# A change to a kernel

A Trainium2 kernel in raw Bass. Each change is traced through the code before it is run; then its result is given, and at the end why.

## The inputs

From the reference program:

~~~python
kernel_name = 'mk_prb_d1_jaxref_r8_3bb996'
_drawn_inputs = setup_inputs
def setup_inputs(seed: int=0):
    np.random.seed(seed)
    _w = jnp.asarray
    def _L0_attn_setup():
        import jax, jax.numpy as jnp
        import numpy as np
        H = 8
        LN_EPS = 1e-05
        key = jax.random.key(seed)
        ks = jax.random.split(key, 4)
        B, S, D = (4, 256, 128)
        x = jax.random.normal(ks[0], (B, S, D), dtype=jnp.float32)
        sc = 1.0 / np.sqrt(D)
        Wq = jax.random.normal(ks[1], (D, D), dtype=jnp.float32) * sc
        Wk = jax.random.normal(ks[2], (D, D), dtype=jnp.float32) * sc
        Wv = jax.random.normal(ks[3], (D, D * H), dtype=jnp.float32) * sc
        return {'x': x, 'Wq': Wq, 'bq': jnp.zeros((D,), jnp.float32), 'Wk': Wk, 'bk': jnp.zeros((D,), jnp.float32), 'Wv': Wv, 'bv': jnp.zeros((D * H,), jnp.float32), 'gamma': jnp.ones((D,), jnp.float32), 'beta': jnp.zeros((D,), jnp.float32)}
    _L0_attn_in = _L0_attn_setup()
    def _L0_ffn_setup():
        import jax, jax.numpy as jnp
        import numpy as np
        key = jax.random.key(seed)
        k_x, k_W, k_b, k_ids, k_w = jax.random.split(key, 5)
        N_ADAPTERS, D_OUT, D_IN = (32, 128, 128)
        B, S = (2, 256)
        K = 8
        x = jax.random.normal(k_x, (B, S, D_IN), dtype=jnp.float32)
        W = jax.random.normal(k_W, (N_ADAPTERS, D_OUT, D_IN), dtype=jnp.float32)
        b = jax.random.normal(k_b, (N_ADAPTERS, D_OUT), dtype=jnp.float32)
        ids = jax.random.randint(k_ids, (K,), 0, N_ADAPTERS, dtype=jnp.int64)
        weights = jax.random.uniform(k_w, (K,), dtype=jnp.float32)
        return {'x': x, 'W': W, 'b': b, 'ids': ids, 'weights': weights}
    _L0_ffn_in = _L0_ffn_setup()
    _d = {'L0_attn_x': _L0_attn_in['x'], 'L0_attn_Wq': _L0_attn_in['Wq'], 'L0_attn_bq': _L0_attn_in['bq'], 'L0_attn_Wk': _L0_attn_in['Wk'], 'L0_attn_bk': _L0_attn_in['bk'], 'L0_attn_Wv': _L0_attn_in['Wv'], 'L0_attn_bv': _L0_attn_in['bv'], 'L0_attn_gamma': _L0_attn_in['gamma'], 'L0_attn_beta': _L0_attn_in['beta'], 'L0_ffn_W': _L0_ffn_in['W'], 'L0_ffn_b': _L0_ffn_in['b'], 'L0_ffn_ids': _L0_ffn_in['ids'], 'L0_ffn_weights': _L0_ffn_in['weights']}
    _x0 = _d['L0_attn_x']
    _d['L0_attn_x'] = jax.random.normal(jax.random.fold_in(jax.random.key(seed), 1), (16, 256, 128), dtype=_x0.dtype)
    del _x0
    return _d
def setup_inputs(seed=0):
    import zlib
    import numpy as np
    out = dict(_drawn_inputs(seed))
    spreads = {'L0_attn_bq': (0.0, 0.8),
     'L0_attn_bk': (0.0, 0.8),
     'L0_attn_bv': (0.0, 0.493),
     'L0_attn_gamma': (1.0, 0.6),
     'L0_attn_beta': (0.0, 0.546)}
    factors = {}
    for name, (base, spread) in spreads.items():
        noise = np.random.default_rng([zlib.crc32(name.encode()), seed]).standard_normal(out[name].shape)
        drawn = base * np.exp(spread * noise) if base else spread * noise
        out[name] = jnp.asarray(drawn.astype(out[name].dtype))
    for name, factor in factors.items():
        out[name] = (out[name] * factor).astype(out[name].dtype)
    return out
~~~

## The kernel

This version passes the check below.

~~~python
from contextlib import ExitStack
import concourse.bass as bass
from concourse import mybir
F32 = mybir.dt.float32
BF16 = mybir.dt.bfloat16
I32 = mybir.dt.int32
ALU = mybir.AluOpType
ACT = mybir.ActivationFunctionType
AX = mybir.AxisListType
P = 128
EPS = 1e-5
LEAD_PROJ, LEAD_VALUES = 5, 2
LEAD_SCORES = 14
STACKS, SCRATCHES, TOKENS, VALUES = 5, 8, 8, 6
EARLY_Z, EARLY_SPLIT = 4, 3
def build(nc, x, Wq, bq, Wk, bk, Wv, bv, gamma, beta, W, b, ids, weights, out):
    B, S, D = x.shape
    HG = Wv.shape[1]
    H = HG // D
    DK = D // H
    G = D // H
    K = ids.shape[0]
    N_AD = W.shape[0]
    TT = S // P
    NT = B * TT
    C = D // G
    A = S // C
    STACK = 6 * DK
    ROWS = STACK + 2
    HALF = H // 2
    SCALE = float(DK) ** -0.5
    assert D == P and A == 32 and G * C == D and HALF * A == P
    scratch = nc.dram_tensor("parts_dram", (SCRATCHES, 6, P * S), BF16, kind="Internal").ap()
    x_tiles = x.rearrange("b (t p) d -> p (b t) d", p=P)
    out_tiles = out.rearrange("b (t p) d -> p (b t) d", p=P)
    with ExitStack() as ctx:
        def sb(name, shape, dt=F32):
            return ctx.enter_context(nc.sbuf_tensor(name, shape, dt))
        def ps(name, shape, dt=F32):
            return ctx.enter_context(nc.psum_tensor(name, shape, dt))
        def sem(name):
            return ctx.enter_context(nc.semaphore(name))
        x_flat = sb("x_flat", [P, NT * D])
        x_sb = x_flat[:, :].rearrange("p (n d) -> p n d", d=D)
        wq_sb, wk_sb = sb("wq_sb", [P, D]), sb("wk_sb", [P, D])
        wq_ord, wk_ord = sb("wq_ord", [P, D]), sb("wk_ord", [P, D])
        wqg, wkg = sb("wqg", [P, D]), sb("wkg", [P, D])
        wv_sb = sb("wv_sb", [P, HG])
        bv_sb = sb("bv_sb", [H * G, H])
        wsel = sb("wsel", [P, K, D])
        bsel = sb("bsel", [K, D])
        ids_sb, ids_col = sb("ids_sb", [1, K], I32), sb("ids_col", [K, 1], I32)
        mix_all = sb("mix_all", [P, K])
        mix_col = sb("mix_col", [K, 1])
        mix_rows = sb("mix_rows", [K, P])
        gamma_col, beta_col = sb("gamma_col", [P, 1]), sb("beta_col", [P, 1])
        bq_col, bk_col = sb("bq_col", [P, 1]), sb("bk_col", [P, 1])
        bias_qk = sb("bias_qk", [P, 2])
        ones = sb("ones", [P, P])
        warm = sb("warm", [P, 2])
        zeros = sb("zeros", [P, S])
        ident = sb("ident", [P, P])
        ident_bf = sb("ident_bf", [P, P], BF16)
        mix_ident = sb("mix_ident", [P, K, P])
        beta_bc = sb("beta_bc", [P, P])
        wv_sum = sb("wv_sum", [P, H * G])
        bv_sum, bv_diag = sb("bv_sum", [H * G, 1]), sb("bv_diag", [H * G, P])
        wv_four, wv_two = sb("wv_four", [P, H * G, H // 2]), sb("wv_two", [P, H * G, H // 4])
        w_vy = sb("w_vy", [P, 2 * D])
        adapter_bias, value_bias = sb("adapter_bias", [P, D]), sb("value_bias", [P, TT, G])
        out_bias = sb("out_bias", [P, TT, D])
        bn = sb("bn", [P, NT, 6])
        mean_var = sb("mean_var", [P, NT * 2])
        var_in, std0, rstd0 = sb("var_in", [P, 2, NT]), sb("std0", [P, 2, NT]), sb("rstd0", [P, 2, NT])
        std, rstd = sb("std", [P, 2, NT]), sb("rstd", [P, 2, NT])
        ratio = sb("ratio", [P, NT])
        z = sb("z", [P, 4, TT, D])
        zt_sb = sb("zt_sb", [P, TOKENS, S])
        qk32 = sb("qk32", [P, 2, 2, S])
        rest = sb("rest", [P, 2, 2, S])
        parts = sb("parts", [P, 2, 6, S], BF16)
        stack = sb("stack", [ROWS, STACKS, 2, H, S], BF16)
        nmax = sb("nmax", [P, 2, H * TT])
        nmax_high, nmax_low = sb("nmax_high", [H * TT, 2, P], BF16), sb("nmax_low", [H * TT, 2, P], BF16)
        probs = sb("probs", [P, H, TT, S])
        values = sb("values", [P, VALUES, TT, H, 2 * G])
        adapters = sb("adapters", [P, VALUES, TT, D])
        att = sb("att", [P, 2, TT, C, 2 * G])
        rden = sb("rden", [P, 2, TT, C])
        normed = sb("normed", [P, 2, TT, D])
        summed = sb("summed", [P, 2, TT, D])
        result = sb("result", [P, 2, TT, D])
        max_ps = [ps(f"max_ps{i}", [P, TT, S]) for i in range(2)]
        exp_ps = [ps(f"exp_ps{i}", [P, TT, S]) for i in range(2)]
        out_ps = ps("out_ps", [P, 2 * S])
        zt_ps = ps("zt_ps", [P, 2 * S])
        qk_ps = ps("qk_ps", [P, 2, S])
        vy_ps = ps("vy_ps", [P, TT, 2 * D])
        nmax_ps = zt_ps[0:H * TT, S:S + P]
        bias_ps = exp_ps[0][:, 0, 0:2]
        vbias_ps = exp_ps[0][:, 0, P:2 * P]
        abias_ps = exp_ps[0][:, 1, 0:P]
        adapt_ps = exp_ps[1][:, 0, 0:P]
        x_loaded = [sem(f"x_loaded{i}") for i in range(4)]
        ids_loaded, qk_loaded, wv_loaded = sem("ids_loaded"), sem("qk_loaded"), sem("wv_loaded")
        bias_loaded, bv_loaded = sem("bias_loaded"), sem("bv_loaded")
        mix_loaded, adapters_loaded, abias_loaded = sem("mix_loaded"), sem("adapters_loaded"), sem("abias_loaded")
        ones_ready, ident_ready = sem("ones_ready"), sem("ident_ready")
        pool_setup, ones_rows, dve_setup = sem("pool_setup"), sem("ones_rows"), sem("dve_setup")
        var_ready, std_ready, rstd_ready = sem("var_ready"), sem("std_ready"), sem("rstd_ready")
        wqk_ready, bias_ready = sem("wqk_ready"), sem("bias_ready")
        wv_summed = sem("wv_summed")
        bias_in_psum, vbias_ready, mix_ready = sem("bias_in_psum"), sem("vbias_ready"), sem("mix_ready")
        mixed_in_psum, mixed_in_sbuf = sem("mixed_in_psum"), sem("mixed_in_sbuf")
        value_weights_ready, out_bias_ready = sem("value_weights_ready"), sem("out_bias_ready")
        z_early, z_late = sem("z_early"), sem("z_late")
        zt_in_psum, zt_in_sbuf = sem("zt_in_psum"), sem("zt_in_sbuf")
        qk_in_psum, qk_in_sbuf = sem("qk_in_psum"), sem("qk_in_sbuf")
        split_early, split_late, parts_stored = sem("split_early"), sem("split_late"), sem("parts_stored")
        stack_loaded = [sem(f"stack_loaded{i}") for i in range(STACKS)]
        rows_loaded = [sem(f"rows_loaded{i}") for i in range(STACKS)]
        max_scores, max_done = sem("max_scores"), sem("max_done")
        nmax_in_psum, high_ready, low_ready = sem("nmax_in_psum"), sem("high_ready"), sem("low_ready")
        exp_scores, exp_done, out_in_psum = sem("exp_scores"), sem("exp_done"), sem("out_in_psum")
        vy_in_psum, values_ready, adapters_ready = sem("vy_in_psum"), sem("values_ready"), sem("adapters_ready")
        att_ready, rden_ready, normed_ready = sem("att_ready"), sem("rden_ready"), sem("normed_ready")
        summed_ready, result_ready = sem("summed_ready"), sem("result_ready")
        stored = [sem(f"stored{i}") for i in range(2)]
        def release(engine, semaphore, value):
            if value > 0:
                engine.wait_ge(semaphore, value)
        def z_done(engine, n):
            if n < EARLY_Z:
                engine.wait_ge(z_early, TT * (n + 1))
            else:
                engine.wait_ge(z_late, TT * (n + 1 - EARLY_Z))
        def split_done(engine, n, step):
            if n < 0:
                return
            if n < EARLY_SPLIT:
                engine.wait_ge(split_early, 3 * n + step)
            else:
                engine.wait_ge(split_late, 3 * (n - EARLY_SPLIT) + step)
        def rows_done(engine, n):
            if n >= 0:
                engine.wait_ge(rows_loaded[n % STACKS], 32 * (n // STACKS + 1))
        STATS = [(0, TT), (TT, 4 * TT), (4 * TT, 8 * TT), (8 * TT, NT)]
        LOADS = 3
        def load_adapters(engine, lo, hi):
            engine.wait_ge(ids_loaded, 32)
            for k in range(lo, hi):
                which = engine.value_load(ids_sb[0:1, k:k + 1], min_val=0, max_val=N_AD - 1)
                engine.dma_start(wsel[:, k, :], W[bass.ds(which, 1)].rearrange("n o i -> o (n i)"))\
                      .then_inc(adapters_loaded, 16)
        block = ctx.enter_context(nc.Block())
        @block.sync
        def _(sp):
            sp.dma_start(x_sb[:, 0:TT, :], x_tiles[:, 0:TT, :]).then_inc(x_loaded[0], 16)
            sp.dma_start(gamma_col[:, :], gamma.rearrange("(p a) -> p a", a=1)).then_inc(qk_loaded, 16)
            sp.dma_start(wq_sb[:, :], Wq).then_inc(qk_loaded, 16)
            sp.dma_start(wk_sb[:, :], Wk).then_inc(qk_loaded, 16)
            sp.dma_start(beta_col[:, :], beta.rearrange("(p a) -> p a", a=1)).then_inc(bias_loaded, 16)
            with nc.allow_non_contiguous_dma(reason="two vectors of 128 numbers, reordered"):
                for bias, col in ((bq, bq_col), (bk, bk_col)):
                    sp.dma_start(col[:, :], bias.rearrange("(h k a) -> k h a", k=DK, a=1)).then_inc(bias_loaded, 16)
            lo, hi = STATS[1]
            sp.dma_start(x_sb[:, lo:hi, :], x_tiles[:, lo:hi, :]).then_inc(x_loaded[1], 16)
            sp.dma_start(wv_sb[:, :], Wv).then_inc(wv_loaded, 16)
            def write_parts(n):
                if n >= B:
                    return
                if n >= SCRATCHES:
                    m = n - SCRATCHES
                    sp.wait_ge(stack_loaded[m % STACKS], 16 * LOADS * (m // STACKS + 1))
                split_done(sp, n, 3)
                sp.dma_start(scratch[n % SCRATCHES].rearrange("r (p s) -> p r s", p=P), parts[:, n % 2, :, :])\
                  .then_inc(parts_stored, 16)
            def read_stack(n):
                if n >= B:
                    return
                s = n % STACKS
                release(sp, exp_scores, (n - STACKS + 1) * H)
                sp.wait_ge(parts_stored, 16 * (n + 1))
                row = 0
                for count in (3, 2, 1):
                    sp.dma_start(
                        stack[row:row + count * DK, s, :, :, :].rearrange("r a h s -> r a (h s)"),
                        scratch[n % SCRATCHES, 3 - count:3 + count, :]
                        .rearrange("(a r) (k n) -> (r k) a n", a=2, k=DK)).then_inc(stack_loaded[s], 16)
                    row += count * DK
            def write_rows(n):
                if 0 <= n < B:
                    s = n % STACKS
                    sp.wait_ge(high_ready, n + 1)
                    sp.dma_start(stack[STACK:STACK + 1, s, 0, :, :].rearrange("r h s -> r (h s)"),
                                 nmax_high[:, n % 2, :]).then_inc(rows_loaded[s], 16)
                    sp.wait_ge(low_ready, n + 1)
                    sp.dma_start(stack[STACK + 1:ROWS, s, 0, :, :].rearrange("r h s -> r (h s)"),
                                 nmax_low[:, n % 2, :]).then_inc(rows_loaded[s], 16)
            def store(n):
                if 0 <= n:
                    sp.wait_ge(result_ready, n + 1)
                    sp.dma_start(out_tiles[:, n * TT:(n + 1) * TT, :], result[:, n % 2, :, :])\
                      .then_inc(stored[n % 2], 16)
            load_adapters(sp, 0, 5)
            write_parts(0)
            load_adapters(sp, 5, K)
            read_stack(0)
            lo, hi = STATS[2]
            sp.dma_start(x_sb[:, lo:hi, :], x_tiles[:, lo:hi, :]).then_inc(x_loaded[2], 16)
            write_parts(1)
            lo, hi = STATS[3]
            sp.dma_start(x_sb[:, lo:hi, :], x_tiles[:, lo:hi, :]).then_inc(x_loaded[3], 16)
            for n in range(2, LEAD_PROJ - 2):
                read_stack(n - 1)
                write_parts(n)
            for i in range(-2, B + 1):
                read_stack(i + LEAD_PROJ - 1)
                store(i - 1)
                write_rows(i + 1)
                write_parts(i + LEAD_PROJ)
            for q in stored:
                sp.wait_ge(q, 16 * B // 2)
        @block.gpsimd
        def _(pool):
            pool.memset(ident[:, :], 0.0).then_inc(pool_setup, 1)
            pool.memset(zeros[:, :], 0.0).then_inc(pool_setup, 1)
            pool.wait_ge(pool_setup, 2)
            pool.affine_select(out=ident[:, :], in_=ident[:, :], compare_op=ALU.not_equal, fill=1.0, base=0,
                               pattern=[[-1, P]], channel_multiplier=1).then_inc(ident_ready, 1)
            pool.wait_ge(ident_ready, 1)
            pool.tensor_copy(ident_bf[:, :], ident[:, :]).then_inc(ident_ready, 1)
            pool.wait_ge(qk_loaded, 48)
            for w, ordered in ((wq_sb, wq_ord), (wk_sb, wk_ord)):
                pool.tensor_copy(ordered[:, :].rearrange("p (k h) -> p k h", k=DK),
                                 w[:, :].rearrange("p (h k) -> p k h", k=DK)).then_inc(wqk_ready, 1)
            pool.memset(values[:, :, :, :, G:2 * G], 1.0).then_inc(pool_setup, 1)
            pool.wait_ge(ids_loaded, 32)
            pool.indirect_dma_start(bsel[:, :], None, b, bass.IndirectOffsetOnAxis(ap=ids_col[:, 0:1], axis=0))\
                .then_inc(abias_loaded, 16)
            def slot_ones(s):
                if s:
                    pool.wait_ge(ones_rows, s)
                pool.memset(stack[STACK:ROWS, s, 1, :, :].rearrange("r h s -> r (h s)").bitcast(F32),
                            1.0 + 0.0019378662109375).then_inc(ones_rows, 1)
            pool.wait_ge(pool_setup, 3)
            slot_ones(0)
            slot_ones(1)
            pool.wait_ge(ones_rows, 2)
            pool.wait_ge(wv_loaded, 16)
            summand = wv_sb[:, :].rearrange("p (n j) -> p n j", j=H)
            for done, total in enumerate((wv_four[:, :, :], wv_two[:, :, :],
                                          wv_sum[:, :].rearrange("p (n a) -> p n a", a=1))):
                half = total.shape[2]
                if done:
                    pool.wait_ge(wv_summed, done)
                pool.tensor_tensor(total, summand[:, :, 0:half], summand[:, :, half:2 * half], ALU.add)\
                    .then_inc(wv_summed, 1)
                summand = total
            pool.wait_ge(wv_summed, 3)
            for s in range(2, STACKS):
                slot_ones(s)
            pool.wait_ge(ones_rows, STACKS)
            def normalize(n):
                if EARLY_Z <= n < B:
                    pool.wait_ge(rstd_ready, 2 if n * TT < STATS[2][0] else 3 if n * TT < STATS[3][0] else 4)
                    release(pool, zt_in_psum, n - 3)
                    for t in range(TT):
                        tile = n * TT + t
                        pool.tensor_scalar(z[:, n % 4, t, :], x_sb[:, tile, :], mean_var[:, tile * 2:tile * 2 + 1],
                                           rstd[:, 1, tile:tile + 1], ALU.subtract, ALU.mult).then_inc(z_late, 1)
            def split(n):
                if EARLY_SPLIT <= n < B:
                    done = 3 * (n - EARLY_SPLIT)
                    qk_n, rest_n = qk32[:, n % 2, :, :], rest[:, n % 2, :, :]
                    low, middle, high = parts[:, n % 2, 0:6:5, :], parts[:, n % 2, 1:5:3, :], parts[:, n % 2, 2:4, :]
                    pool.wait_ge(qk_in_sbuf, 2 * n + 2)
                    split_done(pool, n - 2, 3)
                    pool.tensor_tensor(rest_n, qk_n, high, ALU.subtract).then_inc(split_late, 1)
                    pool.wait_ge(split_late, done + 1)
                    pool.tensor_copy(middle, rest_n).then_inc(split_late, 1)
                    pool.wait_ge(split_late, done + 2)
                    pool.tensor_tensor(low, rest_n, middle, ALU.subtract).then_inc(split_late, 1)
            def divide(n):
                if 0 <= n < B:
                    pool.wait_ge(rden_ready, n + 1)
                    pool.tensor_tensor(
                        normed[:, n % 2, :, :].rearrange("p t (c g) -> p (t c) g", g=G),
                        att[:, n % 2, :, :, 0:G].rearrange("p t c g -> p (t c) g"),
                        rden[:, n % 2, :, :].rearrange("p t (c a) -> p (t c) a", a=1).to_broadcast([P, TT * C, G]),
                        ALU.mult).then_inc(normed_ready, 1)
                    pool.wait_ge(normed_ready, n + 1)
                    pool.wait_ge(summed_ready, n + 1)
                    release(pool, stored[n % 2], 16 * (n // 2))
                    pool.tensor_tensor(result[:, n % 2, :, :].rearrange("p t d -> p (t d)"),
                                       normed[:, n % 2, :, :].rearrange("p t d -> p (t d)"),
                                       summed[:, n % 2, :, :].rearrange("p t d -> p (t d)"), ALU.add)\
                        .then_inc(result_ready, 1)
            def add_tokens(n):
                if 0 <= n < B:
                    pool.wait_ge(adapters_ready, TT * (n + 1))
                    release(pool, result_ready, n - 1)
                    pool.tensor_tensor(summed[:, n % 2, :, :].rearrange("p t d -> p (t d)"),
                                       adapters[:, n % VALUES, :, :].rearrange("p t d -> p (t d)"),
                                       x_flat[:, n * TT * D:(n + 1) * TT * D], ALU.add).then_inc(summed_ready, 1)
            def output_bias():
                pool.wait_ge(mixed_in_sbuf, 3)
                for t in range(TT):
                    last = pool.tensor_tensor(
                        out_bias[:, t, :].rearrange("p (c g) -> p c g", g=G),
                        adapter_bias[:, :].rearrange("p (c g) -> p c g", g=G),
                        value_bias[:, t:t + 1, :].to_broadcast([P, C, G]), ALU.add)
                last.then_inc(out_bias_ready, 1)
            for n in range(EARLY_Z, LEAD_PROJ):
                normalize(n)
            for i in range(-2, B + 1):
                if i == -2:
                    output_bias()
                normalize(i + LEAD_PROJ + 2)
                divide(i - 1)
                split(i + LEAD_PROJ)
                add_tokens(i)
        @block.scalar
        def _(act):
            act.dma_start(ids_sb[:, :], ids.rearrange("(a k) -> a k", a=1)).then_inc(ids_loaded, 16)
            act.dma_start(ids_col[:, :], ids.rearrange("(k a) -> k a", a=1)).then_inc(ids_loaded, 16)
            act.wait_ge(ones_ready, 1)
            nc.scalar.activation(warm[:, 0:1], ones[:, 0:1], ACT.Sqrt)
            act.dma_start(mix_all[:, :], weights.rearrange("(a k) -> a k", a=1).to_broadcast([P, K]))\
               .then_inc(mix_loaded, 16)
            act.dma_start(mix_col[:, :], weights.rearrange("(k a) -> k a", a=1)).then_inc(mix_loaded, 16)
            act.dma_start(bv_sb[:, :], bv.rearrange("(n j) -> n j", j=H)).then_inc(bv_loaded, 16)
            def roots(group):
                lo, hi = STATS[group]
                act.wait_ge(var_ready, 2 * group + 2)
                nc.scalar.activation(std0[:, :, lo:hi], var_in[:, :, lo:hi], ACT.Sqrt).then_inc(std_ready, 1)
            def diagonals(lo, hi):
                for k in range(lo, hi):
                    nc.scalar.activation(mix_ident[:, k, :], ident[:, :], ACT.Copy, scale=mix_all[:, k:k + 1])\
                        .then_inc(mix_ready, 1)
            def mixed():
                act.wait_ge(mixed_in_psum, 1)
                nc.scalar.activation(w_vy[:, D:2 * D], adapt_ps, ACT.Copy).then_inc(mixed_in_sbuf, 1)
                nc.scalar.activation(adapter_bias[:, :], abias_ps, ACT.Copy).then_inc(mixed_in_sbuf, 1)
                for t in range(TT):
                    for j in range(HALF):
                        q, head = slice(A * j, A * j + A), (t * HALF + j) * G
                        last = nc.scalar.activation(value_bias[q, t, :], vbias_ps[q, head:head + G], ACT.Copy)
                last.then_inc(mixed_in_sbuf, 1)
            def exponential(n, u):
                if 0 <= n < B:
                    act.wait_ge(exp_scores, n * H + u + 1)
                    if u % HALF == 0:
                        release(act, out_in_psum, 2 * n + u // HALF - 1)
                    nc.scalar.activation(probs[:, u, :, :], exp_ps[u % 2][:, :, :], ACT.Exp, scale=SCALE)\
                        .then_inc(exp_done, 1)
            def tokens(n):
                if n < B:
                    act.wait_ge(zt_in_psum, n + 1)
                    release(act, vy_in_psum, n - TOKENS + 1)
                    nc.scalar.activation(zt_sb[:, n % TOKENS, :], zt_ps[:, 0:S], ACT.Copy).then_inc(zt_in_sbuf, 1)
            def queries_keys(n, side):
                if n < B:
                    if side == 0:
                        act.wait_ge(qk_in_psum, n + 1)
                        split_done(act, n - 2, 1)
                        release(act, parts_stored, 16 * (n - 1))
                        if n == 0:
                            act.wait_ge(bias_ready, 1)
                    bias = bias_qk[:, side:side + 1]
                    nc.scalar.activation(qk32[:, n % 2, side, :], qk_ps[:, side, :], ACT.Identity, bias=bias)
                    nc.scalar.activation(parts[:, n % 2, 2 + side, :], qk_ps[:, side, :], ACT.Identity, bias=bias)\
                        .then_inc(qk_in_sbuf, 1)
            def maxima(n):
                if 0 <= n < B:
                    act.wait_ge(nmax_in_psum, n + 1)
                    rows_done(act, n - 2)
                    nc.scalar.activation(nmax_high[:, n % 2, :], nmax_ps, ACT.Copy).then_inc(high_ready, 1)
            def value_columns(n):
                if 0 <= n < B:
                    act.wait_ge(vy_in_psum, n + 1)
                    release(act, out_in_psum, 2 * (n - VALUES) + 2)
                    if n == 0:
                        act.wait_ge(pool_setup, 3)
                    for t in range(TT):
                        last = nc.scalar.activation(values[:, n % VALUES, t, :, 0:G],
                                                    vy_ps[:, t, 0:D].rearrange("p (h g) -> p h g", g=G), ACT.Copy)
                    last.then_inc(values_ready, 1)
            roots(0)
            tokens(0)
            queries_keys(0, 0)
            queries_keys(0, 1)
            roots(1)
            tokens(1)
            act.wait_ge(mix_loaded, 32)
            act.wait_ge(ident_ready, 1)
            diagonals(0, 2)
            for n in range(1, LEAD_PROJ - 2):
                queries_keys(n, 0)
                queries_keys(n, 1)
                tokens(n + 1)
                diagonals(2 * n, 2 * n + 2)
            diagonals(2 * LEAD_PROJ - 4, K)
            roots(2)
            for i in range(-2, B + 1):
                exponential(i, 0)
                queries_keys(i + LEAD_PROJ, 0)
                if i == -2:
                    mixed()
                exponential(i, 1)
                queries_keys(i + LEAD_PROJ, 1)
                exponential(i, 2)
                maxima(i + 1)
                exponential(i, 3)
                value_columns(i + LEAD_VALUES)
                if i == -2:
                    roots(3)
                    nc.scalar.activation(warm[:, 1:2], ones[:, 0:1], ACT.Exp)
                exponential(i, 4)
                exponential(i, 5)
                exponential(i, 6)
                tokens(i + LEAD_PROJ + 1)
                exponential(i, 7)
        @block.vector
        def _(dve):
            done = [0]
            def link(ins):
                done[0] += 1
                ins.then_inc(dve_setup, 1)
                dve.wait_ge(dve_setup, done[0])
            mv = mean_var[:, :].rearrange("p (n a) -> p n a", a=2)
            def tile_statistics(lo, hi):
                for n in range(lo, hi):
                    last = nc.vector.bn_stats(bn[:, n, :], x_sb[:, n, :])
                link(last)
                for n in range(lo, hi):
                    last = nc.vector.bn_aggr(mv[:, n, :], bn[:, n, :])
                link(last)
            def variances(group):
                lo, hi = STATS[group]
                nc.vector.tensor_scalar(var_in[:, 0, lo:hi], mv[:, lo:hi, 1], EPS, None, ALU.add).then_inc(var_ready, 1)
                nc.vector.tensor_scalar(var_in[:, 1, lo:hi], mv[:, lo:hi, 1], 1.0 + EPS, EPS * EPS,
                                        ALU.mult, ALU.add).then_inc(var_ready, 1)
            def statistics(group):
                dve.wait_ge(x_loaded[group], 16)
                tile_statistics(*STATS[group])
                variances(group)
            def deviations(group):
                lo, hi = STATS[group]
                v, s0, r0 = var_in[:, :, lo:hi], std0[:, :, lo:hi], rstd0[:, :, lo:hi]
                s1, r1 = std[:, :, lo:hi], rstd[:, :, lo:hi]
                dve.wait_ge(std_ready, group + 1)
                link(nc.vector.reciprocal(r0, s0))
                link(nc.vector.tensor_tensor(s1, v, r0, ALU.mult))
                link(nc.vector.tensor_tensor(s1, s1, s0, ALU.add))
                link(nc.vector.tensor_scalar(s1, s1, 0.5, None, ALU.mult))
                nc.vector.reciprocal(r1, s1).then_inc(rstd_ready, 1)
                dve.wait_ge(rstd_ready, group + 1)
                link(nc.vector.tensor_tensor(ratio[:, lo:hi], std[:, 1, lo:hi], rstd[:, 0, lo:hi], ALU.mult))
            def normalize(n):
                if n < EARLY_Z:
                    for t in range(TT):
                        tile = n * TT + t
                        nc.vector.tensor_scalar(z[:, n % 4, t, :], x_sb[:, tile, :], mean_var[:, tile * 2:tile * 2 + 1],
                                                rstd[:, 1, tile:tile + 1], ALU.subtract, ALU.mult).then_inc(z_early, 1)
            def split(n):
                if n < EARLY_SPLIT:
                    qk_n, rest_n = qk32[:, n % 2, :, :], rest[:, n % 2, :, :]
                    low, middle, high = parts[:, n % 2, 0:6:5, :], parts[:, n % 2, 1:5:3, :], parts[:, n % 2, 2:4, :]
                    dve.wait_ge(qk_in_sbuf, 2 * n + 2)
                    nc.vector.tensor_tensor(rest_n, qk_n, high, ALU.subtract).then_inc(split_early, 1)
                    dve.wait_ge(split_early, 3 * n + 1)
                    nc.vector.tensor_copy(middle, rest_n).then_inc(split_early, 1)
                    dve.wait_ge(split_early, 3 * n + 2)
                    nc.vector.tensor_tensor(low, rest_n, middle, ALU.subtract).then_inc(split_early, 1)
            def weights():
                dve.wait_ge(qk_loaded, 48)
                for w, scaled in ((wq_sb, wqg), (wk_sb, wkg)):
                    nc.vector.tensor_scalar(scaled[:, :].rearrange("p (k h) -> p k h", k=DK),
                                            w[:, :].rearrange("p (h k) -> p k h", k=DK),
                                            gamma_col[:, :], None, ALU.mult).then_inc(wqk_ready, 1)
            def biases():
                dve.wait_ge(bias_in_psum, 1)
                dve.wait_ge(bias_loaded, 48)
                nc.vector.tensor_tensor(bias_qk[:, 0:1], bias_ps[:, 0:1], bq_col[:, :], ALU.add)
                nc.vector.tensor_tensor(bias_qk[:, 1:2], bias_ps[:, 1:2], bk_col[:, :], ALU.add).then_inc(bias_ready, 1)
            def value_biases():
                dve.wait_ge(bv_loaded, 16)
                link(nc.vector.tensor_reduce(bv_sum[:, :], bv_sb[:, :], AX.X, ALU.add))
                nc.vector.tensor_scalar(bv_diag[:, :], ident[:, :], bv_sum[:, :], None, ALU.mult)
                nc.vector.tensor_scalar(beta_bc[:, :], ones[:, :], beta_col[:, :], None, ALU.mult)
                dve.wait_ge(mix_loaded, 32)
                nc.vector.tensor_scalar(mix_rows[:, :], ones[0:K, :], mix_col[:, :], None, ALU.mult)\
                    .then_inc(vbias_ready, 1)
                dve.wait_ge(wv_summed, 3)
                nc.vector.tensor_scalar(w_vy[:, 0:D], wv_sum[:, :], gamma_col[:, :], None, ALU.mult)\
                    .then_inc(value_weights_ready, 1)
            def maximum(n, u):
                if 0 <= n < B:
                    if u == 0:
                        release(dve, nmax_in_psum, n - 1)
                    dve.wait_ge(max_scores, n * H + u + 1)
                    nc.vector.tensor_reduce(nmax[:, n % 2, u * TT:(u + 1) * TT], max_ps[u % 2][:, :, :], AX.X,
                                            ALU.max, negate=True).then_inc(max_done, 1)
            def maxima_low(n):
                if 0 <= n < B:
                    dve.wait_ge(high_ready, n + 1)
                    rows_done(dve, n - 2)
                    nc.vector.tensor_tensor(nmax_low[:, n % 2, :], nmax_ps, nmax_high[:, n % 2, :], ALU.subtract)\
                        .then_inc(low_ready, 1)
            def mixture(n):
                if 0 <= n < B:
                    if n == 0:
                        dve.wait_ge(out_bias_ready, 1)
                    dve.wait_ge(values_ready, n + 1)
                    release(dve, summed_ready, n - VALUES + 1)
                    for t in range(TT):
                        tile = n * TT + t
                        nc.vector.scalar_tensor_tensor(adapters[:, n % VALUES, t, :], vy_ps[:, t, D:2 * D],
                                                       ratio[:, tile:tile + 1], out_bias[:, t, :],
                                                       ALU.mult, ALU.add).then_inc(adapters_ready, 1)
            def attended(n):
                if 0 <= n < B:
                    dve.wait_ge(out_in_psum, 2 * n + 2)
                    release(dve, normed_ready, n - 1)
                    nc.vector.transpose(att[:, n % 2, :, :, :].rearrange("p t c g -> p (t c) g"),
                                        out_ps[:, :].rearrange("p (t a c) -> p t c a", t=TT, c=C))\
                        .then_inc(att_ready, 1)
            def denominators(n):
                if 0 <= n < B:
                    dve.wait_ge(att_ready, n + 1)
                    nc.vector.reciprocal(rden[:, n % 2, :, :], att[:, n % 2, :, :, G]).then_inc(rden_ready, 1)
            nc.vector.memset(ones[:, :], 1.0).then_inc(ones_ready, 1)
            statistics(0)
            deviations(0)
            normalize(0)
            weights()
            biases()
            statistics(1)
            deviations(1)
            normalize(1)
            normalize(2)
            split(0)
            value_biases()
            normalize(3)
            for n in range(1, EARLY_SPLIT):
                split(n)
            statistics(2)
            deviations(2)
            def ahead(n, u):
                maximum(n + (u + LEAD_SCORES) // H, (u + LEAD_SCORES) % H)
            for i in range(-2, B + 1):
                ahead(i, 0)
                ahead(i, 1)
                attended(i - 1)
                denominators(i - 1)
                ahead(i, 2)
                ahead(i, 3)
                maxima_low(i + 1)
                if i == -2:
                    statistics(3)
                ahead(i, 4)
                mixture(i + LEAD_VALUES)
                ahead(i, 5)
                if i == -2:
                    deviations(3)
                ahead(i, 6)
                ahead(i, 7)
        @block.tensor
        def _(pe):
            issued = {"zt": 0, "nmax": 0}
            pe.wait_ge(ident_ready, 2)
            def keep_warm(count):
                for _ in range(count):
                    nc.tensor.matmul(out_ps[:, :], ident_bf[:, :], zeros[:, :].bitcast(BF16), start=True, stop=True,
                                     skip_group_check=True)
            def biases():
                pe.wait_ge(wqk_ready, 4)
                pe.wait_ge(bias_loaded, 48)
                nc.tensor.matmul(bias_ps[:, 0:1], wq_ord[:, :], beta_col[:, :], start=True, stop=True)
                nc.tensor.matmul(bias_ps[:, 1:2], wk_ord[:, :], beta_col[:, :], start=True, stop=True)\
                  .then_inc(bias_in_psum, 1)
            def mixing():
                pe.wait_ge(bias_ready, 1)
                pe.wait_ge(vbias_ready, 1)
                pe.wait_ge(wv_summed, 3)
                nc.tensor.matmul(vbias_ps, beta_bc[:, :], wv_sum[:, :], start=True, stop=False)
                nc.tensor.matmul(vbias_ps, ones[:, :], bv_diag[:, :], start=False, stop=True)
                pe.wait_ge(abias_loaded, 16)
                nc.tensor.matmul(abias_ps, mix_rows[:, :], bsel[:, :], start=True, stop=True)
                pe.wait_ge(mix_ready, K)
                pe.wait_ge(adapters_loaded, 16 * K)
                for k in range(K):
                    last = nc.tensor.matmul(adapt_ps, wsel[:, k, :], mix_ident[:, k, :],
                                            start=(k == 0), stop=(k == K - 1))
                last.then_inc(mixed_in_psum, 1)
            def score(n, u):
                if 0 <= n < B:
                    s = n % STACKS
                    if u == 0:
                        pe.wait_ge(stack_loaded[s], 16 * LOADS * (n // STACKS + 1))
                    release(pe, max_done, n * H + u - 1)
                    for t in range(TT):
                        last = nc.tensor.matmul(max_ps[u % 2][:, t, :], stack[0:STACK, s, 0, u, t * P:(t + 1) * P],
                                                stack[0:STACK, s, 1, u, :], start=True, stop=True)
                    last.then_inc(max_scores, 1)
            def ahead(n, u):
                score(n + (u + LEAD_SCORES) // H, (u + LEAD_SCORES) % H)
            def shifted(n, u):
                if 0 <= n < B:
                    s = n % STACKS
                    if u == 0:
                        rows_done(pe, n)
                        if n < STACKS:
                            pe.wait_ge(ones_rows, n + 1)
                    release(pe, exp_done, n * H + u - 1)
                    if n * H + u < 2:
                        pe.wait_ge(mixed_in_sbuf, 3)
                    for t in range(TT):
                        last = nc.tensor.matmul(exp_ps[u % 2][:, t, :], stack[:, s, 1, u, t * P:(t + 1) * P],
                                                stack[:, s, 0, u, :], start=True, stop=True)
                    last.then_inc(exp_scores, 1)
            def product(n, group):
                if 0 <= n < B:
                    pe.wait_ge(exp_done, n * H + (group + 1) * HALF)
                    if group == 0:
                        pe.wait_ge(values_ready, n + 1)
                        release(pe, att_ready, n)
                    for t in range(TT):
                        for j in range(HALF):
                            u = group * HALF + j
                            last = nc.tensor.matmul(out_ps[j * A:(j + 1) * A, group * S:(group + 1) * S],
                                                    values[:, n % VALUES, t, u, :], probs[:, u, t, :],
                                                    start=(t == 0), stop=(t == TT - 1), skip_group_check=True)
                    last.then_inc(out_in_psum, 1)
            def transposes(n):
                if n < B:
                    z_done(pe, n)
                    release(pe, zt_in_sbuf, issued["zt"])
                    release(pe, low_ready, issued["nmax"])
                    for t in range(TT):
                        last = nc.tensor.transpose(zt_ps[:, t * P:(t + 1) * P], z[:, n % 4, t, :], ident[:, :])
                    last.then_inc(zt_in_psum, 1)
                    issued["zt"] += 1
            def maxima(n):
                if 0 <= n < B:
                    pe.wait_ge(max_done, n * H + H)
                    release(pe, zt_in_sbuf, issued["zt"])
                    release(pe, low_ready, issued["nmax"])
                    nc.tensor.transpose(nmax_ps, nmax[:, n % 2, :], ident[:, :]).then_inc(nmax_in_psum, 1)
                    issued["nmax"] += 1
            def queries_keys(n):
                if n < B:
                    pe.wait_ge(zt_in_sbuf, n + 1)
                    release(pe, qk_in_sbuf, 2 * n)
                    for side, w in enumerate((wqg, wkg)):
                        last = nc.tensor.matmul(qk_ps[:, side, :], w[:, :], zt_sb[:, n % TOKENS, :],
                                                start=True, stop=True)
                    last.then_inc(qk_in_psum, 1)
            def values_adapters(n):
                if 0 <= n < B:
                    if n == 0:
                        pe.wait_ge(value_weights_ready, 1)
                        pe.wait_ge(mixed_in_sbuf, 3)
                    pe.wait_ge(zt_in_sbuf, n + 1)
                    release(pe, adapters_ready, n * TT)
                    for t in range(TT):
                        last = nc.tensor.matmul(vy_ps[:, t, :], zt_sb[:, n % TOKENS, t * P:(t + 1) * P], w_vy[:, :],
                                                start=True, stop=True)
                    last.then_inc(vy_in_psum, 1)
            keep_warm(7)
            transposes(0)
            biases()
            queries_keys(0)
            keep_warm(4)
            transposes(1)
            for n in range(1, LEAD_PROJ - 2):
                queries_keys(n)
                transposes(n + 1)
                keep_warm(4)
            mixing()
            for i in range(-2, B + 1):
                ahead(i, 0)
                shifted(i, 0)
                queries_keys(i + LEAD_PROJ)
                ahead(i, 1)
                shifted(i, 1)
                product(i - 1, 1)
                ahead(i, 2)
                shifted(i, 2)
                ahead(i, 3)
                maxima(i + 1)
                shifted(i, 3)
                values_adapters(i + LEAD_VALUES)
                ahead(i, 4)
                shifted(i, 4)
                ahead(i, 5)
                shifted(i, 5)
                transposes(i + LEAD_PROJ + 1)
                ahead(i, 6)
                shifted(i, 6)
                product(i, 0)
                ahead(i, 7)
                shifted(i, 7)
    return nc
_INS = ['L0_attn_x', 'L0_attn_Wq', 'L0_attn_bq', 'L0_attn_Wk', 'L0_attn_bk', 'L0_attn_Wv', 'L0_attn_bv',
        'L0_attn_gamma', 'L0_attn_beta', 'L0_ffn_W', 'L0_ffn_b', 'L0_ffn_ids', 'L0_ffn_weights']
_OUTS = [((16, 256, 128), 'float32')]
def kernel(**inputs):
    import numpy as _np
    import concourse.bacc as _bacc
    from concourse import mybir as _mybir
    from concourse.bass_utils import run_bass_kernel_spmd as _run
    nc = _bacc.Bacc("TRN2", target_bir_lowering=False, num_devices=1)
    arrays, args = {}, []
    for name in _INS:
        a = _np.ascontiguousarray(inputs[name])
        arrays[f"in_{name}_dram"] = a
        args.append(nc.dram_tensor(f"in_{name}_dram", a.shape, _mybir.dt.from_np(a.dtype), kind="ExternalInput").ap())
    for i, (shape, dtype) in enumerate(_OUTS):
        dt = _mybir.dt.from_np(_np.dtype(dtype))
        args.append(nc.dram_tensor(f"out_{i}_dram", shape, dt, kind="ExternalOutput").ap())
    build(nc, *args)
    r = _run(nc, [arrays], core_ids=[0])
    return r.results[0]["out_0_dram"]
~~~

## The check

Each version is built for the chip and then run in the instruction-level simulator with its race detector on. The run must end, and the outputs must be finite and agree with the reference within bounds. A version can fail by a data race, a semaphore race, a deadlock, NaN or inf, wrong values, a read of memory that it has not written, or a refusal by the build. The simulator fills memory that was never written with NaN and refuses most reads of bytes that still belong to an earlier tile. The race detector takes semaphore waits and drains, with what follows from them, as order. Queue order serves between TensorE's matmuls and transposes, except in the row-tile case below; on another engine it does not order a compute instruction's write after an earlier compute instruction's read, whatever the distance. It also counts as data races, when nothing orders them, two engines on one PSUM bank and 32-partition quadrant, reads included; two matmuls from different row tiles of one tiling mode into one bank and quadrant; and two Pool instructions in which different Q7 cores both read or both write the same 16 partitions, the cores being counted from each operand's start partition. A wait on an engine's compute instruction covers its earlier compute instructions. Most reads of SBUF or PSUM bytes last written under another tensor's name are refused, padding included.

## Change 1, to the kernel above

~~~diff
--- before.py
+++ after.py
@@ -9,10 +9,10 @@
 AX = mybir.AxisListType
 P = 128
 EPS = 1e-5
-LEAD_PROJ, LEAD_VALUES = 5, 2
+LEAD_PROJ, LEAD_VALUES = 6, 2
 LEAD_SCORES = 14
-STACKS, SCRATCHES, TOKENS, VALUES = 5, 8, 8, 6
-EARLY_Z, EARLY_SPLIT = 4, 3
+STACKS, SCRATCHES, TOKENS, VALUES = 5, 8, 9, 6
+EARLY_Z, EARLY_SPLIT = 3, 3
 def build(nc, x, Wq, bq, Wk, bk, Wv, bv, gamma, beta, W, b, ids, weights, out):
     B, S, D = x.shape
     HG = Wv.shape[1]
@@ -144,7 +144,7 @@
         def rows_done(engine, n):
             if n >= 0:
                 engine.wait_ge(rows_loaded[n % STACKS], 32 * (n // STACKS + 1))
-        STATS = [(0, TT), (TT, 4 * TT), (4 * TT, 8 * TT), (8 * TT, NT)]
+        STATS = [(0, TT), (TT, 3 * TT), (3 * TT, 8 * TT), (8 * TT, NT)]
         LOADS = 3
         def load_adapters(engine, lo, hi):
             engine.wait_ge(ids_loaded, 32)
@@ -163,9 +163,9 @@
             with nc.allow_non_contiguous_dma(reason="two vectors of 128 numbers, reordered"):
                 for bias, col in ((bq, bq_col), (bk, bk_col)):
                     sp.dma_start(col[:, :], bias.rearrange("(h k a) -> k h a", k=DK, a=1)).then_inc(bias_loaded, 16)
-            lo, hi = STATS[1]
-            sp.dma_start(x_sb[:, lo:hi, :], x_tiles[:, lo:hi, :]).then_inc(x_loaded[1], 16)
-            sp.dma_start(wv_sb[:, :], Wv).then_inc(wv_loaded, 16)
+            for group in range(1, 3):
+                lo, hi = STATS[group]
+                sp.dma_start(x_sb[:, lo:hi, :], x_tiles[:, lo:hi, :]).then_inc(x_loaded[group], 16)
             def write_parts(n):
                 if n >= B:
                     return
@@ -202,16 +202,18 @@
                     sp.wait_ge(result_ready, n + 1)
                     sp.dma_start(out_tiles[:, n * TT:(n + 1) * TT, :], result[:, n % 2, :, :])\
                       .then_inc(stored[n % 2], 16)
-            load_adapters(sp, 0, 5)
+            load_adapters(sp, 0, 4)
             write_parts(0)
-            load_adapters(sp, 5, K)
             read_stack(0)
-            lo, hi = STATS[2]
-            sp.dma_start(x_sb[:, lo:hi, :], x_tiles[:, lo:hi, :]).then_inc(x_loaded[2], 16)
+            sp.dma_start(wv_sb[:, :], Wv).then_inc(wv_loaded, 16)
+            load_adapters(sp, 4, 6)
             write_parts(1)
+            read_stack(1)
             lo, hi = STATS[3]
             sp.dma_start(x_sb[:, lo:hi, :], x_tiles[:, lo:hi, :]).then_inc(x_loaded[3], 16)
-            for n in range(2, LEAD_PROJ - 2):
+            load_adapters(sp, 6, K)
+            write_parts(2)
+            for n in range(3, LEAD_PROJ - 2):
                 read_stack(n - 1)
                 write_parts(n)
             for i in range(-2, B + 1):
@@ -311,14 +313,16 @@
                         adapter_bias[:, :].rearrange("p (c g) -> p c g", g=G),
                         value_bias[:, t:t + 1, :].to_broadcast([P, C, G]), ALU.add)
                 last.then_inc(out_bias_ready, 1)
-            for n in range(EARLY_Z, LEAD_PROJ):
-                normalize(n)
+            normalize(3)
+            normalize(4)
+            split(3)
+            normalize(5)
             for i in range(-2, B + 1):
-                if i == -2:
-                    output_bias()
                 normalize(i + LEAD_PROJ + 2)
                 divide(i - 1)
                 split(i + LEAD_PROJ)
+                if i == -1:
+                    output_bias()
                 add_tokens(i)
         @block.scalar
         def _(act):
@@ -392,28 +396,34 @@
             queries_keys(0, 1)
             roots(1)
             tokens(1)
+            queries_keys(1, 0)
+            queries_keys(1, 1)
+            tokens(2)
+            queries_keys(2, 0)
+            queries_keys(2, 1)
+            roots(2)
             act.wait_ge(mix_loaded, 32)
             act.wait_ge(ident_ready, 1)
-            diagonals(0, 2)
-            for n in range(1, LEAD_PROJ - 2):
-                queries_keys(n, 0)
-                queries_keys(n, 1)
-                tokens(n + 1)
-                diagonals(2 * n, 2 * n + 2)
-            diagonals(2 * LEAD_PROJ - 4, K)
-            roots(2)
+            diagonals(0, K)
+            tokens(3)
+            queries_keys(3, 0)
+            queries_keys(3, 1)
+            tokens(4)
             for i in range(-2, B + 1):
                 exponential(i, 0)
                 queries_keys(i + LEAD_PROJ, 0)
-                if i == -2:
+                if i == -1:
                     mixed()
                 exponential(i, 1)
                 queries_keys(i + LEAD_PROJ, 1)
                 exponential(i, 2)
                 maxima(i + 1)
                 exponential(i, 3)
-                value_columns(i + LEAD_VALUES)
-                if i == -2:
+                if i == -1:
+                    value_columns(0)
+                if i > -2:
+                    value_columns(i + LEAD_VALUES)
+                if i == -1:
                     roots(3)
                     nc.scalar.activation(warm[:, 1:2], ones[:, 0:1], ACT.Exp)
                 exponential(i, 4)
@@ -541,12 +551,11 @@
             normalize(1)
             normalize(2)
             split(0)
+            statistics(2)
+            split(1)
+            deviations(2)
+            split(2)
             value_biases()
-            normalize(3)
-            for n in range(1, EARLY_SPLIT):
-                split(n)
-            statistics(2)
-            deviations(2)
             def ahead(n, u):
                 maximum(n + (u + LEAD_SCORES) // H, (u + LEAD_SCORES) % H)
             for i in range(-2, B + 1):
@@ -557,12 +566,13 @@
                 ahead(i, 2)
                 ahead(i, 3)
                 maxima_low(i + 1)
-                if i == -2:
+                if i == -1:
+                    mixture(0)
                     statistics(3)
                 ahead(i, 4)
-                mixture(i + LEAD_VALUES)
+                mixture(i + LEAD_VALUES if i > -2 else -1)
                 ahead(i, 5)
-                if i == -2:
+                if i == -1:
                     deviations(3)
                 ahead(i, 6)
                 ahead(i, 7)
@@ -677,8 +687,6 @@
             for n in range(1, LEAD_PROJ - 2):
                 queries_keys(n)
                 transposes(n + 1)
-                keep_warm(4)
-            mixing()
             for i in range(-2, B + 1):
                 ahead(i, 0)
                 shifted(i, 0)
@@ -691,7 +699,11 @@
                 ahead(i, 3)
                 maxima(i + 1)
                 shifted(i, 3)
-                values_adapters(i + LEAD_VALUES)
+                if i == -1:
+                    mixing()
+                    values_adapters(0)
+                if i > -2:
+                    values_adapters(i + LEAD_VALUES)
                 ahead(i, 4)
                 shifted(i, 4)
                 ahead(i, 5)
~~~

### Trace

1. Hunks, in order.
 - Constants: LEAD_PROJ 5→6, TOKENS 8→9 (`zt_sb`), EARLY_Z 4→3 (which engine writes `z`).
 - STATS: groups become tiles 0-1, 2-5, 6-15, 16-31.
 - SP: `x_loaded[2]` load moves earlier, `wv_sb` load later; adapter loads become 0-3, 4-5, 6-7; `read_stack(1)` and `write_parts(2)` are unrolled, loop covers n=3.
 - Pool: prologue is normalize 3, 4, split 3, normalize 5; `output_bias` moves to i=-1 after `split(5)`.
 - Act: prologue unrolled; `mixed`, `value_columns(0)` and `roots(3)` move to i=-1.
 - DVE: `statistics(2)`, `deviations(2)` go among the splits; `normalize(3)` leaves; `mixture(0)`, `statistics(3)`, `deviations(3)` move to i=-1.
 - PE: three `keep_warm(4)` go; `mixing` and `values_adapters(0)` move to i=-1 after `shifted(-1,3)`.

2. Coverage of `z`. DVE writes n=0,1,2 on `z_early`. Pool runs 3, 4, 5, then `normalize(i + LEAD_PROJ + 2)` from 6 on, so none is skipped. `z_late` reads 2 after batch 3, matching `TT * (n + 1 - EARLY_Z)` = 2. Slot n%4: batch 3 takes fresh slot 3; batch 4 takes slot 0 after `release(pool, zt_in_psum, 1)`; batch 7 takes slot 3 after value 4. The overwrite of DVE's slot 0 is ordered, since PE waited `z_early` before that transpose.

3. Statistics groups. Batch 3 has tile 6; `n * TT < STATS[2][0]` is 6<6, false, so Pool waits `rstd_ready` 3. Batch 7 (tile 14) takes 3, batch 8 takes 4. DVE's own `normalize(1)` and `normalize(2)` use tiles 2-5, produced by group 1. Values and waits agree.

4. Prologue cycle? DVE: split(0), statistics(2), split(1), deviations(2), split(2). `deviations(2)` waits `std_ready` 3 from `roots(2)`, which follows Act `queries_keys(2)`. That needs `qk_in_psum` 3, `split_early` 1 and `parts_stored` 16. The last comes from `write_parts(0)`, needing only split(0). PE `queries_keys(2)` needs `zt_in_sbuf` 3 from `tokens(2)`, which Act issues earlier, and stands before `transposes(3)`, the first user of `z_late`. No edge returns to `deviations(2)`.

5. Does late `wv_loaded` block Pool in a ring? SP issues it after `read_stack(0)`, needing split(0). split(0) needs Pool only for `wqk_ready` and `ident_ready`, both before `pool.wait_ge(wv_loaded, 16)`. Then normalize(3), normalize(4), split(3) run; split(3) waits `qk_in_sbuf` 8 from Act `queries_keys(3)`, whose input is batch 3. PE `transposes(4)` needs batch 4, written before split(3). `transposes(5)` at i=-2 needs normalize(5), after split(3). Acyclic.

6. SP and `parts_stored`. Can one wait be met by another DMA's partial increments? The Trainium skill's DMA page warns that two DMAs in flight on one semaphore allow that. The order is write 0, read 0 (waits 16), write 1, read 1 (waits 32), write 2, read 2 (waits 48), write 3, read 3, write 4. Each write follows a wait for every earlier one, so only one is in flight. In the loop `read_stack(i+5)` precedes `write_parts(i+6)` likewise.

7. Parts slots. Act `queries_keys(3)` waits `split_early` 4 and `parts_stored` 32, covering batch 1 in slot 1. Pool split(3) waits `split_early` 6 before reusing `rest`. Batch 4 waits 7 and 48 on Act, 9 on Pool. Split sequence 3, 4 (i=-2), 5 (i=-1) is complete; write 4 waits `split_late` 6.

8. A longer lead with five stacks: does SP now stall something PE needs? At i=0 `read_stack(5)` waits `exp_scores` 8, all of shifted(0), and `write_rows(1)` stands behind it. shifted(0) needs `write_rows(0)`, issued at i=-1. In iteration i PE also needs stack i+2 (read at i-3) and `qk_in_sbuf` 2(i+6), supplied by Act at i-1; Act's `queries_keys(i+6)` needs write i+4, issued at SP's i-2. `maxima_low(i+1)` needs rows i-1, issued at i-2. PE therefore reaches shifted(i,7) without SP's iteration i. `store(i-1)` needs product(i-1,1), early in PE iteration i. At i=11 and above reads return at once and stores drain.

9. Scratch reuse: write 8 at i=2 waits `stack_loaded[0]` 48. Read 5 has by then been issued on that semaphore. Could it fill a missing read 0? Read 5 followed `exp_scores` 8, which followed PE's wait for `stack_loaded[0]` 48. No.

10. `zt_sb`: `tokens(9)` at i=2 waits `vy_in_psum` 1, the last reader of slot 0; `queries_keys(0)` precedes it on PE. At i, `tokens(i+7)` waits i-1, reached by batch i-2. Space grows 1 KiB; the declared tensors come to about 156 KiB against about 208.

11. Moved `mixing`, the likeliest knot. At i=-1 Act stands in `mixed()` until PE passes score(0,6), queries_keys(5), score(0,7), score(1,0), score(1,1) and maxima(0). These need `qk_in_sbuf` 10 and `zt_in_sbuf` 6, both given by Act at i=-2, and `max_done` 8 from DVE, which reaches `maxima_low(0)` only after maximum(1,1). `mixing` needs `vbias_ready`, `mix_ready` 8, `adapters_loaded` 128, all prologue. Then Act proceeds to queries_keys(5,1), which releases Pool split(5), then `output_bias`.

12. After it: values_adapters(0) waits `mixed_in_sbuf` 3; Act maxima(0) and value_columns(0) follow; DVE mixture(0) waits `out_bias_ready` and `values_ready` 1; PE values_adapters(1) waits `adapters_ready` 2, so the `vy_ps` bank is free of both readers. Act value_columns(1) then completes; roots(3) waits `var_ready` 8 from statistics(3), standing after mixture(0) on DVE; mixture(1) waits `values_ready` 2; deviations(3) gets `std_ready` 4. Every waiter's source stands earlier in its own queue.

13. PSUM banks. `vbias_ps`, `abias_ps` and `adapt_ps` lie in the `exp_ps` banks; no score for exp is issued before i=0, and shifted(0,0), (0,1) wait `mixed_in_sbuf` 3. Overwriting `bias_ps` follows `bias_ready`. `vbias` finishes before `abias` starts with `start=True`; the PSUM page of the Trainium skill says such a start clears bits, not data, so the finished sums stay. The removed `keep_warm` calls only wrote `out_ps`, overwritten later with `start`.

14. Tables and Pool neighbours: roots(3) precedes the first Exp at i=0. Moved Pool instructions use all 128 partitions, so each core meets its own rows.

15. Weighing: no fault was found. The riskiest access is `values_adapters(1)` rewriting `vy_ps` at i=-1 with Act and DVE both reading it; `release(pe, adapters_ready, n * TT)` with mixture's `values_ready` wait closes it. The version is expected to run through with unchanged arithmetic.

Verdict before the run: it passes the check (chance of passing: 91 in 100).

### Result

The version passed the check.

## Why change 1 passed

A near version deadlocked:

~~~text
DeadlockException: Deadlock detected!
simulate(): machine quiescent with 22 timeline(s) still parked — deadlock:
  core 0 I-1434: parked on SemWait { wait: SyncWait { sync_type: semaphore, id: 152, ant_name: Some("high_ready"), wait_mode: sem_ge_imm, wait_value: Some(1), wait_reg: None }, receive_overhead_ns: 7 }
  core 0 I-197: parked on SemWait { wait: SyncWait { sync_type: semaphore, id: 137, ant_name: Some("split_late"), wait_mode: sem_ge_imm, wait_value: Some(3), wait_reg: None }, receive_overhead_ns: 0 }
[cut]
~~~

From that version to this one:

~~~diff
--- before.py
+++ after.py
@@ -314,12 +314,14 @@
                         value_bias[:, t:t + 1, :].to_broadcast([P, C, G]), ALU.add)
                 last.then_inc(out_bias_ready, 1)
-            for n in range(EARLY_Z, LEAD_PROJ):
-                normalize(n)
+            normalize(3)
+            normalize(4)
+            split(3)
+            normalize(5)
             for i in range(-2, B + 1):
-                if i == -1:
-                    output_bias()
                 normalize(i + LEAD_PROJ + 2)
                 divide(i - 1)
                 split(i + LEAD_PROJ)
+                if i == -1:
+                    output_bias()
                 add_tokens(i)
         @block.scalar
~~~

Raising LEAD_PROJ to 6 is most fragile at batch 3's split. Pool's loop calls `split(i + LEAD_PROJ)` from i = -2, so it starts at batch 4; DVE splits only n < 3. The prologue's `split(3)` is the only producer of that batch. In the original kernel LEAD_PROJ was 5, so the loop itself began with split(3).

The near version had only normalize(3), (4), (5) there. `write_parts(3)` waits for `split_late` 3; that is the printed wait of I-197, on SP. Pool's split(4) adds one and then waits for `done + 1` = 4. The counter stays at 1. Act's `queries_keys(5, 0)` accepts that 1 for `split_done(act, 3, 1)`, but then needs `parts_stored` 64, which only write 3 can complete. Act never reaches `maxima(0)`, so `high_ready` stays 0. I-1434 is likely DVE in `maxima_low(0)`, since SP is already parked earlier in its queue.

With `split(3)` between normalize(4) and normalize(5), its input comes from batch 3 and nothing it needs depends on batch 5, so no cycle forms. The rule comes from the code: every count waited for needs an instruction that adds it. Whether the `output_bias` move matters alone was not run; the printed waits show no cycle from it.

On a chip. No chip run of this version is shown, and a pass in the simulator leaves that open.

The trace in hindsight. The forecast was right. Steps 5 and 7 decided it: step 5 placed split(3) after normalize(4) and before normalize(5), and step 7 found the sequence 3, 4, 5 complete with write 4 at `split_late` 6. The near run shows why that completeness matters.

Step 1 is false in "three keep_warm(4) go": the old loop was `range(1, LEAD_PROJ - 2)` with LEAD_PROJ 5, two trips, so two such calls disappear. Nothing rests on it. Step 14 is loose in "the first Exp at i=0": the first `ACT.Exp` is the one on `warm` at i=-1, directly after `roots(3)`, so the order it states still holds.

Step 15 named `vy_ps` as the riskiest access; its guard holds, but the missing-split risk is the one the near run exposed. The pass settles the doubts about waiting cycles in steps 4, 5, 8, 11 and 12 for the simulator. No step rested on left-out lines.

To carry over. When a pipeline lead grows, list for each stage which batches the prologue, the early engine and the loop handle, and check that no batch falls between them. A later batch's increments may satisfy a low wait on a shared counter and so move the stall elsewhere.
